# A change to a kernel

A Trainium2 kernel in raw Bass. Each change is traced through the code before it is run; then its result is given, and at the end why.

## The inputs

From the reference program:

~~~python
kernel_name = 'mk_decoder_postln_d4_seqx_r8_32d529'
~~~

The reference program's inputs, by name, type and shape:

~~~text
x: float32 [4, 256, 128]
ctx_1024: float32 [4, 256, 128]
mask_Bx1xSxS2_ik1: int32 [4, 1, 256, 256]
L0_attn_A_log: float32 [128, 16]
L0_attn_W_xdt: float32 [64, 128]
L0_attn_b_xdt: float32 [64]
L0_attn_W_dt: float32 [128, 64]
L0_attn_b_dt: float32 [128]
L0_attn_W_B: float32 [16, 128]
L0_attn_b_B: float32 [16]
L0_attn_W_C: float32 [16, 128]
L0_attn_b_C: float32 [16]
L0_attn_D: float32 [128]
L0_xattn_Wq: float32 [128, 128]
L0_xattn_bq: float32 [128]
L0_xattn_Wk: float32 [128, 128]
L0_xattn_bk: float32 [128]
L0_xattn_Wv: float32 [128, 128]
L0_xattn_bv: float32 [128]
L0_xattn_Wo: float32 [128, 128]
L0_xattn_bo: float32 [128]
L0_ffn_qw: float32 [128, 128]
L0_ffn_qb: float32 [128]
L0_ffn_kw: float32 [128, 32]
L0_ffn_kb: float32 [32]
L0_ffn_vw: float32 [128, 32]
L0_ffn_vb: float32 [32]
L0_ffn_ow: float32 [128, 128]
L0_ffn_ob: float32 [128]
L0_ffn_gate_w: float32 [128, 8]
L0_ffn_w1: float32 [8, 128, 256]
L0_ffn_w2: float32 [8, 256, 128]
L0_ffn_norm1_w: float32 [128]
L0_ffn_norm2_w: float32 [128]
L1_attn_weight: float32 [2048, 128]
L1_xattn_w_q: float32 [128, 128]
L1_xattn_w_k: float32 [128, 128]
L1_xattn_w_v: float32 [128, 128]
L1_xattn_w_o: float32 [128, 128]
L1_ffn_Wg: float32 [128, 8]
L1_ffn_bg: float32 [8]
L1_ffn_W1: float32 [8, 128, 256]
L1_ffn_b1: float32 [8, 256]
L1_ffn_W2: float32 [8, 256, 128]
L1_ffn_b2: float32 [8, 128]
L2_attn_w_qkv: float32 [128, 384]
L2_attn_b_qkv: float32 [384]
L2_attn_w_out: float32 [128, 128]
L2_attn_b_out: float32 [128]
L2_xattn_adj: float32 [256, 256]
L2_xattn_Wq: float32 [128, 128]
L2_xattn_bq: float32 [128]
L2_xattn_Wk: float32 [128, 128]
L2_xattn_bk: float32 [128]
L2_xattn_Wv: float32 [128, 128]
L2_xattn_bv: float32 [128]
L2_xattn_Wo: float32 [128, 128]
L2_xattn_bo: float32 [128]
L2_ffn_gate_w: float32 [8, 128]
L2_ffn_w1: float32 [8, 512, 128]
L2_ffn_w2: float32 [8, 128, 512]
L2_ffn_w3: float32 [8, 512, 128]
L3_attn_Wq: float32 [128, 1024]
L3_attn_Wk: float32 [128, 1024]
L3_attn_Wv: float32 [128, 1024]
L3_attn_Wo: float32 [1024, 128]
L3_attn_Kq: float32 [16, 64, 64]
L3_attn_Kk: float32 [16, 64, 64]
L3_xattn_Wq: float32 [128, 128]
L3_xattn_Wkv: float32 [16, 128]
L3_xattn_Wc: float32 [128, 128]
L3_ffn_Wr: float32 [128, 8]
L3_ffn_br: float32 [8]
L3_ffn_W1: float32 [8, 128, 256]
L3_ffn_b1: float32 [8, 256]
L3_ffn_W2: float32 [8, 256, 128]
L3_ffn_b2: float32 [8, 128]
~~~

## The kernel

This version passes the check below. Parts that the changes do not touch are left out, as marked.

~~~python
from contextlib import ExitStack
import concourse.bass as bass
from concourse import mybir
B, S, D = 4, 256, 128
NH, DH = 16, 8
NT = B * S
TPB = S // 128
NTT = NT // 128
NE = 8
SCALE = float(DH) ** -0.5
NEG = -1e30
CAPACITY = int(1.25 * NT * 2 / NE)
LN_EPS = 1e-5
RMS_EPS = 1e-6
NSTATE, DT_RANK = 16, 64
# ... lines 16 to 20 left out
NPAIR = NH // 2
NBUF_P = 8
NBUF_L = 4
NROWS = 3
LEAD = 3
SLOT_HEAD = [s // 2 + NPAIR * (s % 2) for s in range(NH)]
CROSS = (0, 3, 5)
SELF_WIDE = 2
CAUSAL = 4
MASKED = 5
GATHERED = 6
SUBLAYERS = [("mamba", 0), ("attn", 0), ("attn", 1), ("moe", 0), ("attn", 2), ("attn", 3), ("moe", 1),
             ("attn", 4), ("attn", 5), ("moe", 2), ("linear", 0), ("attn", 6), ("moe", 3)]
SUB_OF = {x: s for s, x in enumerate(SUBLAYERS)}
LAST = len(SUBLAYERS) - 1
MOE_F = (256, 256, 512, 256)
def finish_steps(s, b):
    steps = [("STAT", s, b)]
# ... lines 39 to 44 left out
def spread(main, side):
    out, n = [], len(main)
    for i, steps in enumerate(main):
        out += steps
        out += side[i * len(side) // n:(i + 1) * len(side) // n]
    return out
def gates_after(s, b):
    return [("GATE", SUBLAYERS[s + 1][1], b)] if s < LAST and SUBLAYERS[s + 1][0] == "moe" else []
def finish(s, b):
    return finish_steps(s, b) + gates_after(s, b)
def project(a, b):
    steps = []
# ... lines 57 to 78 left out
def attention_run(layers, before):
# ... lines 80 to 83 left out
    for n, (a, b) in enumerate(order):
        now = NPAIR * n
        for i in range(NPAIR):
            put(now + i, 0, [("P2", a, b, i)])
            at = now - NPAIR + i - LEAD
# ... lines 89 to 120 left out
    flat = [lanes[0] + lanes[1] + lanes[2] + lanes[3] for lanes in slots]
    last = NPAIR * len(order)
    out = values(SELF_WIDE, 0) if layers[0] == SELF_WIDE else []
# ... lines 124 to 145 stand in the diff
    for c in range(2):
        out += spread([[("MB", n, c), ("MC", n, c)] for n in range(NSTATE)], side)
        side = [("MY", 0)] + finish(0, 0) + [("MY", 1)] + finish(0, 1) + start
    return out, {b: [("MY", b)] + finish(0, b) for b in (2, 3)}
def linear_steps(before):
    s = SUB_OF[("linear", 0)]
    out = [("LC", w, i) for i in range(2) for w in range(2)]
    units = [(b, half) for b in range(B) for half in range(2)]
    parts = [(w, b, t, half) for b, half in units for t in range(TPB) for w in range(2)]
    waiting = []
    for i in range(len(parts) + 6):
        if i % 4 == 2 and i >= 6:
            pb, ph = units[(i - 6) // 4]
            for g in range(4 * ph, 4 * ph + 4):
                waiting += [("LA", pb, 2 * g), ("LA", pb, 2 * g + 1)] + ([("LO", pb, g - 1)] if g % 4 else [])
            waiting.append(("LO", pb, 4 * ph + 3))
            if ph:
                waiting += [("LX", pb, t, j) for t in range(TPB) for j in range(2)] + [("LY", pb)] + finish(s, pb)
        if i in (4, 12):
            waiting += before.get(2 + (i > 4), [])
        slots = [[], [], []]
        if i < len(parts):
            w, b, t, half = parts[i]
# ... lines 169 to 183 left out
def schedule():
    out, before = mamba_steps(attention_start([0, 1]))
    run, tail = attention_run([0, 1], before)
    out += run
    for m, layers in ((0, [2, 3]), (1, [4, 5])):
        part, before = experts(m, tail, attention_start(layers))
        out += part
        run, tail = attention_run(layers, before)
        out += run
    part, before = experts(2, tail, [])
    out += part + linear_steps(before) + attention_start([6])
# ... lines 195 to 234 stand in the diff
        res = sb("res", [128, 2, TPB, D])
        stats = sb("stats", [128, TPB, 6])
        mv = sb("mv", [128, 2, TPB, 2])
# ... lines 238 to 250 left out
        msT = sb("msT", [2 * NH, 2, S], bf16)
        P = sb("P", [128, NBUF_P, TPB * S])
        og = sb("og", [128, 2, 4, S])
# ... lines 254 to 260 stand in the diff
        causal_k = sb("causal_k", [128, 128], bf16)
        keep_past = sb("keep_past", [128, S + 128], bf16)
        earlier = sb("earlier", [128, 128])
        ones = sb("ones", [128, 128])
# ... lines 265 to 268 left out
        b2 = sb("b2", [NE, 2, D])
# ... lines 270 to 272 left out
        w2 = sb("w2", [128, NE, 4, D])
# ... lines 274 to 281 left out
        gden = sb("gden", [128, TPB, 1])
        gz = sb("gz", [128, TPB, 1])
        gtmp = sb("gtmp", [128, NE])
# ... lines 285 to 291 stand in the diff
        def carve(*shape, room=None):
            n = 1
            for k in shape:
                n *= k
            base = area[:, :] if room is None else room
            v = base[:, at[0]:at[0] + n]
            at[0] += n
            assert at[0] <= base.shape[1], at[0]
            if len(shape) > 1:
                names = " ".join(f"a{i}" for i in range(len(shape)))
                v = v.rearrange(f"p ({names}) -> p {names}", **{f"a{i}": k for i, k in enumerate(shape)})
            return v
# ... lines 304 to 308 left out
        at[0] = 0
        hs, gc = carve(2, 512, room=w2_room), carve(2, 512, room=w2_room)
        wx_dt, w_dt = carve(DT_RANK, room=w2_room), carve(D, room=w2_room)
        wBC, negA, bBC, vecs = (carve(2, NSTATE, room=w2_room), carve(NSTATE, room=w2_room),
                                carve(2, NSTATE, room=w2_room), carve(4, room=w2_room))
        iota_i = area[:, 0:S].bitcast(i32)
        at[0] = 0
# ... lines 316 to 323 stand in the diff
        at[0] = 0
        lraw_w = carve(2, 8, D)
        lraw_k = carve(2, 8, FD)
        at[0] = 0
        le, lv = carve(3, 8, 2, FD), carve(TPB, NH, HD + 1)
        at[0] = 0
        lf, lo = carve(2, 8, 2, FD, room=w2_room), carve(TPB, NH * HD, room=w2_room)
        loT = og
        at[0] = 0
        ctx_tok = w13[:, 1].rearrange("p e f -> p (e f)")[:, 0:NTT * D].rearrange("p (t d) -> p t d", d=D)
        gq, one_hot, one_hotT, memT = carve(S), carve(2, S), carve(2, S), carve(2, S)
        at[0] = 0
        adj, biasf, unused = carve(2, 2 * S), carve(2, 2, 2 * S), carve(2, S)
        mask = area[:, at[0]:at[0] + 2 * 4 * S].bitcast(i32).rearrange("p (b o n) -> p b o n", b=2, o=2)
        at[0] += 2 * 4 * S
        one_col = sb("one_col", [128, 1])
        clipped = sem("clipped")
        lmax_v = sb("lmax", [128, 2, 8])
# ... lines 342 to 347 stand in the diff
        split_done, parts_stored, rows_in = sem("split_done"), sem("parts_stored"), [sem(f"rows_in{i}") for i in range(NROWS)]
        shift_in = [sem(f"shift_in{i}") for i in range(NROWS)]
        mask_more = [sem("mask2_in"), sem("mask3_in")]
        shift_done, bias_sum, biased, z_ones = sem("shift_done"), sem("bias_sum"), sem("biased"), sem("z_ones")
        stat_done, rstd_done, norm_done = sem("stat_done"), sem("rstd_done"), sem("norm_done")
        dve_chain, act_chain, pool_chain = sem("dve_chain"), sem("act_chain"), sem("pool_chain")
# ... lines 354 to 359 stand in the diff
        unit = {(st[1], st[2]): i for i, st in enumerate(units)}
        exps = [(st, p) for st in steps if st[0] == "P2" for p in range(2)]
        exp_no = {(*st[1:3], st[3] + NPAIR * p): i + 1 for i, (st, p) in enumerate(exps)}
        def weighs(n):
            (_, a, b, i), p = exps[n]
            return ("ZV", b, i + NPAIR * p) if a == SELF_WIDE else ("PV", a, b, i // 2)
        def last_scores(n):
# ... lines 367 to 372 stand in the diff
            eng.wait_ge(read[st[0]], banks_of(st) * count[st])
        def full(eng, st):
            eng.wait_ge(filled[st[0]], banks_of(st) * count[st])
# ... lines 376 to 381 left out
        def _(sp):
            def load(dst, name, to):
                sp.dma_start(dst, I[name]).then_inc(to, 16)
# ... lines 385 to 402 left out
            for st in steps:
                if st[0] == "SPLIT":
                    n = unit[st[1:]]
                    sp.wait_ge(split_done, n + 1)
                    if n >= 2:
                        sp.wait_ge(rows_in[(n - 2) % NROWS], 192 * ((n - 2) // NROWS + 1))
                    sp.dma_start(scratch[n % 2].rearrange("q k p t -> p (q k) t"),
                                 parts[:, n % 2].rearrange("p q k t -> p (q k) t")).then_inc(parts_stored, 16)
                elif st[0] == "ROWS":
                    n = unit[st[1:]]
                    sp.wait_ge(parts_stored, 16 * (n + 1))
                    if n >= NROWS:
                        full(sp, last_scores(n - NROWS))
                    else:
                        sp.wait_ge(consts, 1)
                    for row, np_, *firsts in PART_RUNS:
                        for q, rows in enumerate((QR, KR)):
                            part = scratch[n % 2, q, firsts[q]:firsts[q] + np_].rearrange("k (d h) t -> (k d) h t", d=DH)
                            for p in range(2):
                                to = rows[64 * p + DH * row:64 * p + DH * (row + np_), n % NROWS, :, :]
                                sp.dma_start(to, part[:, NPAIR * p:NPAIR * (p + 1), :]).then_inc(rows_in[n % NROWS], 16)
                elif st[0] == "SHIFT":
                    n = unit[st[1:]]
                    finished(sp, ("MT", *st[1:]))
                    for part in range(2):
# ... lines 428 to 433 stand in the diff
                    load(w1[:, :, 0:256], "w1_0", moe_in)
                    load(w2[:, :, 0:2, :], "w2_0", moe_in)
                elif st == ("BIAS", 0, 0):
# ... lines 437 to 439 left out
                elif st[0] == "BIAS" and st[2] == 1 and st[1] < 2:
                    b = st[1]
                    sp.wait_ge(bias_sum, count[st])
                    load(mask[:, b], f"mask{b + 2}", mask_more[b])
                elif st == ("MO", 0, 1, NE - 1):
                    full(sp, st)
                    load(w1[:, :, 0:256], "w1_1", moe_in)
# ... lines 447 to 453 stand in the diff
                elif st == ("MO", 2, 1, NE - 1):
                    full(sp, st)
                    load(lw[:, 2, :], "lin_v", lin_in)
# ... lines 457 to 468 left out
                elif st[0] == "NORM" and st[1] == LAST:
                    b = st[2]
                    sp.wait_ge(norm_done, count[st])
                    sp.dma_start(out[b].rearrange("(t p) d -> p t d", p=128),
                                 x_tok[:, TPB * b:TPB * (b + 1), :]).then_inc(out_done, 16)
            sp.wait_ge(out_done, 16 * B)
        def wide_sum(b):
            return og[:, unit[(SELF_WIDE, b)] % 2, 0, :].rearrange("p (t d) -> p t d", d=D)
# ... lines 477 to 480 left out
        def _(pe):
            def src(a, b):
# ... lines 483 to 485 left out
            def wait_x(s, b):
                if s:
                    finished(pe, ("XT", s - 1, b))
            pe.wait_ge(consts_pool, 1)
            pe.wait_ge(mamba_in, 16 * N_MAMBA)
            for st in steps:
# ... lines 492 to 500 stand in the diff
                if k == "DT":
                    last = nc.tensor.matmul(bk[0:DT_RANK, :], wx_dt[:, :], xT[:, 512 * st[1]:512 * (st[1] + 1)], start=True, stop=True)
                elif k == "DZ":
                    finished(pe, ("DT", st[1]))
# ... lines 505 to 513 left out
                elif k == "XT":
                    _, s, b = st
                    pe.wait_ge(norm_done, count[("NORM", s, b)])
                    for t in range(TPB):
                        last = nc.tensor.transpose(bk[:, t * 128:(t + 1) * 128], x_tok[:, TPB * b + t, :], ident[:, :])
                elif k == "GQ":
                    b = st[1]
                    wait_x(SUB_OF[("attn", GATHERED)], b)
# ... lines 522 to 611 left out
                elif k == "ZV":
# ... lines 613 to 616 left out
                    pe.wait_ge(read["P2"], e)
# ... lines 618 to 636 left out
                elif k == "GATE":
                    _, m, b = st
                    wait_x(SUB_OF[("moe", m)], b)
# ... lines 640 to 673 stand in the diff
                    for h in range(8):
                        last = nc.tensor.matmul(bk[:, h * FD:(h + 1) * FD], lraw_w[64 * i:64 * i + 64, w, h, :], lraw_k[64 * i:64 * i + 64, w, h, :], start=True, stop=True)
                elif k == "LV":
                    _, b, t, half = st
                    last = nc.tensor.matmul(bk[:, :], xT[:, b * S + t * 128:b * S + (t + 1) * 128], lw[:, 2, half * 512:(half + 1) * 512], start=True, stop=True)
                elif k == "LF":
                    _, w, b, t, half = st
                    wait_x(SUB_OF[("linear", 0)], b)
                    finished(pe, ("LC", w, half))
                    last = nc.tensor.matmul(bk[:, :], xT[:, b * S + t * 128:b * S + (t + 1) * 128], lw[:, w, half * 512:(half + 1) * 512], start=True, stop=True)
                elif k == "LT":
                    _, w, b, t, half, i = st
                    pe.wait_ge(clipped, count[("LK", w, b, t, half)])
# ... lines 687 to 694 left out
                elif k == "LO":
# ... lines 696 to 698 left out
                    for t in range(TPB):
                        for j in range(2):
                            h, to = 2 * g + j, (2 * t + j) * 66
                            for i in range(t + 1):
                                last = nc.tensor.matmul(bk[:, to:to + HD + 1], P[:, (count[("LA", b, h)] - 1) % NBUF_L, (t + i) * 128:(t + i + 1) * 128],
                                                        lv[:, i, h, :], start=(i == 0), stop=(i == t))
# ... lines 705 to 718 left out
        def _(act):
            chain = [0]
            def link(ins):
                chain[0] += 1
                ins.then_inc(act_chain, 1)
                act.wait_ge(act_chain, chain[0])
# ... lines 725 to 727 left out
            for st in steps:
                k = st[0]
                bk = psum(st) if k in POOL_OF else None
                if k == "DT":
                    full(act, st)
                    nc.scalar.activation(xdt[0:DT_RANK, 512 * st[1]:512 * (st[1] + 1)], bk[0:DT_RANK, :], ACT.Identity,
                                         bias=vecs[0:DT_RANK, 2:3]).then_inc(read[k], 1)
# ... lines 735 to 761 left out
                elif k == "GT":
                    full(act, st)
                    nc.scalar.copy(one_hotT.rearrange("p m s -> p (m s)"), bk[:, :]).then_inc(read[k], 1)
                elif k == "GM":
                    b = st[1]
                    full(act, st)
                    nc.scalar.copy(memT[:, b % 2, :], bk[:, 0:S]).then_inc(read[k], 1)
                elif k == "QK":
# ... lines 770 to 777 left out
                    nc.scalar.activation(qk32[:, n % 2, 1, :], bk[:, S:2 * S], ACT.Identity, bias=bqk[:, a, 1:2]).then_inc(read[k], 1)
                elif k == "Z":
# ... lines 780 to 785 left out
                    nc.scalar.copy(Z[:, b % 2, i // 4, 4 * (i % 4):4 * (i % 4) + 4, 0:D], bk[:, :].rearrange("p (h d) -> p h d", d=D)).then_inc(read[k], 1)
                elif k == "MT":
# ... lines 788 to 790 left out
                    if n >= 2:
                        act.wait_ge(shift_in[(n - 2) % NROWS], 64 * ((n - 2) // NROWS + 1))
                    nc.scalar.copy(msT[:, n % 2, :], bk[0:2 * NH, 0:S]).then_inc(read[k], 1)
# ... lines 794 to 799 stand in the diff
                        if e > NBUF_P:
                            full(act, weighs(e - 1 - NBUF_P))
                        act.wait_ge(filled[k], e)
                        if st[1] == MASKED:
                            act.wait_ge(biased, e - exp_no[(MASKED, 0, 0)] + 1)
                        nc.scalar.activation(P[:, (e - 1) % NBUF_P, 0:width], psum(st, p)[:, 0:width], ACT.Exp, scale=SCALE).then_inc(read[k], 1)
                elif k == "PV":
# ... lines 807 to 811 left out
                    elif n >= 2:
                        act.wait_ge(stat_done, stat_no[("STAT", SUB_OF[("attn", SELF_WIDE)], units[n - 2][2])])
                    nc.scalar.copy(og[:, n % 2, g, :], bk[:, 0:S]).then_inc(read[k], 1)
                elif k == "OX":
                    _, a, b = st
                    full(act, st)
                    if count[st] > 1:
                        act.wait_ge(filled["Y"], count[st] - 1)
                    nc.scalar.copy(oT[:, :], bk[:, 0:S]).then_inc(read[k], 1)
                elif k == "GATE":
                    _, m, b = st
                    act.wait_ge(top_done, count[st])
                    flat = gw[:, :, :].rearrange("p t e -> p (t e)")
# ... lines 825 to 832 stand in the diff
                    if m == 2:
                        i = count[("MG", m, c, e, f)]
                        if i > 2:
# ... lines 836 to 848 stand in the diff
                    nc.scalar.copy(lw[:, w, i * 512:(i + 1) * 512], bk[:, :]).then_inc(read[k], 1)
                elif k == "LV":
                    _, b, t, half = st
# ... lines 852 to 856 left out
                    nc.scalar.copy(lv[:, t, 8 * half:8 * half + 8, 0:HD], bk[:, :].rearrange("p (h d) -> p h d", d=HD)).then_inc(read[k], 1)
                elif k == "LF":
                    i = count[st]
                    act.wait_ge(read[k], i)
                    if i > 3:
                        act.wait_ge(filled["LT"], 2 * (i - 3))
                    nc.scalar.activation(le[:, (i - 1) % 3].rearrange("p h a f -> p (h a f)"), lf[:, (i - 1) % 2].rearrange("p h a f -> p (h a f)"), ACT.Exp).then_inc(lexp_done, 1)
                elif k == "LT":
                    _, w, b, t, half, i = st
# ... lines 866 to 869 left out
                    nc.scalar.copy(featT[:, w, h:h + 4, t * 128:(t + 1) * 128], bk[:, :].rearrange("p (h s) -> p h s", h=4)).then_inc(read[k], 1)
                elif k == "LX":
# ... lines 872 to 875 left out
                    nc.scalar.copy(loT[:, t, 2 * i:2 * i + 2, :].rearrange("p a b -> p (a b)"), bk[:, :]).then_inc(read[k], 1)
        @block.gpsimd
        def _(pool):
            chain = [0]
            def link(ins):
                chain[0] += 1
                ins.then_inc(pool_chain, 1)
                pool.wait_ge(pool_chain, chain[0])
# ... lines 884 to 952 left out
        def _(dve):
            chain = [0]
            def link(ins):
                chain[0] += 1
                ins.then_inc(dve_chain, 1)
                dve.wait_ge(dve_chain, chain[0])
# ... lines 959 to 983 left out
            for st in steps:
# ... lines 985 to 992 left out
                elif k == "MB":
# ... lines 994 to 996 left out
                    V_.scalar_tensor_tensor(out=bu[:, (i - 1) % 2, :], in0=bk[:, :], scalar=bBC[:, 0, n:n + 1], in1=dtu[:, 512 * c:512 * (c + 1)],
                                            op0=ALU.add, op1=ALU.mult).then_inc(read[k], 1)
                    dve.wait_ge(read[k], i)
                    dve.wait_ge(abar_done, i)
                    for b in range(2):
                        part = slice(b * S, (b + 1) * S)
                        last = V_.tensor_tensor_scan(hs[:, (i - 1) % 2, part], abar[:, (i - 1) % 2, part], bu[:, (i - 1) % 2, part], 0.0, ALU.mult, ALU.add)
                        if b == 0:
                            last.then_inc(dve_chain, 1)
                            chain[0] += 1
                    last.then_inc(scan_done, 1)
                elif k == "MC":
# ... lines 1009 to 1012 left out
                    dve.wait_ge(dve_chain, chain[0])
                    if i > 2:
                        dve.wait_ge(yacc_done, i - 2)
                    V_.scalar_tensor_tensor(out=gc[:, (i - 1) % 2, :], in0=bk[:, :], scalar=bBC[:, 1, n:n + 1], in1=hs[:, (i - 1) % 2, :],
                                            op0=ALU.add, op1=ALU.mult).then_inc(read[k], 1)
                elif k == "MY":
# ... lines 1019 to 1022 left out
                    V_.tensor_tensor(yacc[:, c], yacc[:, c], xT[:, c], ALU.add).then_inc(state_out, 1)
                elif k == "STAT":
                    _, s, b = st
                    kind, a = SUBLAYERS[s]
                    r, x = res[:, b % 2], x_tok[:, TPB * b:TPB * (b + 1), :]
                    if kind == "mamba":
# ... lines 1029 to 1034 stand in the diff
                        src = None
                    if src:
                        full(dve, src)
                        y = psum(src)[:, 0:S].rearrange("p (t d) -> p t d", t=TPB)
                        if kind == "mamba":
                            V_.tensor_copy(r, y).then_inc(read[src[0]], 1)
                        else:
                            V_.tensor_tensor(r, y, x, ALU.add).then_inc(read[src[0]], 1)
                        finished(dve, src)
# ... lines 1044 to 1051 stand in the diff
                    dve.wait_ge(rstd_done, stat_no[("STAT", s, b)])
                    for t in range(TPB):
                        link(V_.scalar_tensor_tensor(out=res[:, b % 2, t, :], in0=res[:, b % 2, t, :], scalar=rstd[:, b % 2, t:t + 1], in1=norm_w[:, 1, :],
                                                     op0=ALU.mult, op1=ALU.mult))
                    link(V_.tensor_tensor(res[:, b % 2], res[:, b % 2], x_before[:, TPB * b:TPB * (b + 1), :], ALU.add))
                    statistics(res[:, b % 2], b, False)
                elif k == "NORM":
                    _, s, b = st
                    dve.wait_ge(rstd_done, stat_no[("STAT2" if SUBLAYERS[s] == ("moe", 0) else "STAT", s, b)])
                    if SUBLAYERS[s] == ("attn", 1):
                        link(V_.tensor_copy(x_before[:, TPB * b:TPB * (b + 1), :], x_tok[:, TPB * b:TPB * (b + 1), :]))
                    for t in range(TPB):
# ... lines 1064 to 1068 left out
                        if t < TPB - 1:
                            last.then_inc(dve_chain, 1)
                            chain[0] += 1
                    last.then_inc(norm_done, 1)
                    dve.wait_ge(norm_done, count[st])
                    dve.wait_ge(dve_chain, chain[0])
# ... lines 1075 to 1084 left out
                elif k == "SM":
                    _, a, b, i = st
                    for p in range(2):
                        sc = psum(st, p)
                        to = mx[:, unit[(a, b)] % 2, :, i + NPAIR * p]
# ... lines 1090 to 1121 left out
                elif k == "ZV":
# ... lines 1123 to 1126 left out
                    for t in range(TPB):
                        to = wide_sum(b)[:, t, :]
# ... lines 1129 to 1157 left out
                elif k == "BIAS":
# ... lines 1159 to 1165 left out
                    to = biasf[:, b % 2, way]
# ... lines 1167 to 1169 left out
                elif k == "GATE":
# ... lines 1171 to 1173 left out
                    V_.tensor_tensor(logits[:, :, :], lg, gate_b[:, m:m + 1, :].to_broadcast([128, TPB, NE]), ALU.add).then_inc(read[k], 1)
# ... lines 1175 to 1182 left out
                    else:
                        V_.tensor_tensor(gw[:, :, :], top[:, :, :], top[:, :, 0:1].to_broadcast([128, TPB, 8]), ALU.subtract).then_inc(top_done, 1)
                    dve.wait_ge(gate_exp, count[st])
# ... lines 1186 to 1196 left out
                    for t in range(TPB):
# ... lines 1198 to 1201 left out
                        if m == 0:
                            ch = chosen[:, TPB * b + t, :]
                            link(V_.tensor_scalar(ch, iota[:, 0:NE], top_atf[:, t, 0:1], None, ALU.is_equal))
                            link(V_.scalar_tensor_tensor(out=ch, in0=iota[:, 0:NE], scalar=top_atf[:, t, 1:2], in1=ch, op0=ALU.is_equal, op1=ALU.add))
# ... lines 1206 to 1246 stand in the diff
                    f = bk[:, :].rearrange("p (h f) -> p h f", f=FD)
                    link(V_.reduce_max(lmax_v[:, 0, :], f, AX.X))
                    link(V_.tensor_reduce(lmax_v[:, 1, :], f, AX.X, ALU.min))
# ... lines 1250 to 1252 left out
                    V_.scalar_tensor_tensor(out=lf[:, (i - 1) % 2, :, 1, :], in0=f, scalar=-1.0, in1=lmax_v[:, 1, :].unsqueeze(2).to_broadcast([128, 8, FD]),
                                            op0=ALU.mult, op1=ALU.add).then_inc(read[k], 1)
# ... lines 1255 to 1266 left out
                elif k == "LA":
# ... lines 1268 to 1270 left out
                    if i > 4:
                        dve.wait_ge(filled["LO"], (i - 5) // 2 + 1)
                    V_.tensor_tensor(P[:, (i - 1) % NBUF_L, 0:S + 128], bk[:, 0:S + 128], keep_past[:, :], ALU.mult).then_inc(read[k], 1)
# ... lines 1274 to 1290 left out
def kernel(**inputs):
# ... lines 1292 to 1315 left out
    bias = [
# ... lines 1317 to 1324 left out
    bias = np.stack([np.stack(x) for x in bias])
# ... lines 1326 to 1340 left out
    def up(a):
        return a.transpose(1, 0, 2)
    def down(a):
# ... lines 1344 to 1370 left out
    }
    arrays = {k: np.ascontiguousarray(v) for k, v in arrays.items()}
    nc = bacc.Bacc("TRN2", target_bir_lowering=False, num_devices=1)
# ... lines 1374 to 1379 stand in the diff
~~~

## The check

Each version is built for the chip and then run in the instruction-level simulator with its race detector on. The run must end, and the outputs must be finite and agree with the reference within bounds. A version can fail by a data race, a semaphore race, a deadlock, NaN or inf, wrong values, a read of memory that it has not written, or a refusal by the build. The simulator fills memory that was never written with NaN and refuses most reads of bytes that still belong to an earlier tile. The race detector takes semaphore waits and drains, with what follows from them, as order. Queue order serves between TensorE's matmuls and transposes, except in the row-tile case below; on another engine it does not order a compute instruction's write after an earlier compute instruction's read, whatever the distance. It also counts as data races, when nothing orders them, two engines on one PSUM bank and 32-partition quadrant, reads included; two matmuls from different row tiles of one tiling mode into one bank and quadrant; and two Pool instructions in which different Q7 cores both read or both write the same 16 partitions, the cores being counted from each operand's start partition. A wait on an engine's compute instruction covers its earlier compute instructions. Most reads of SBUF or PSUM bytes last written under another tensor's name are refused, padding included.

## Change 1, to the kernel above

~~~diff
--- before.py
+++ after.py
@@ -124,22 +124,42 @@
     return out + [x for slot in flat[:last] for x in slot], [x for slot in flat[last:] for x in slot]
 def moe_chunk(m, c):
     nf = MOE_F[m] // 128
-    main = []
-    for e in range(NE):
-        for f in range(nf):
-            main.append([("MH", m, c, e, f)] + ([("MG", m, c, e, f)] if m == 2 else []))
-            if f == nf - 1 and e:
-                main.append([("MO", m, c, e - 1)])
-    return main + [[("MO", m, c, NE - 1)]]
+    late = 2 if m != 2 else 0
+    units = [(e, f) for e in range(NE) for f in range(nf)]
+    main = [[("XG", m, c, 0), ("XG", m, c, 1)] if m == 2 else []]
+    for i in range(len(units) + late + 2):
+        step = []
+        if i < len(units):
+            e, f = units[i]
+            step += [("MH", m, c, e, f)] + ([("MG", m, c, e, f)] if m == 2 else [])
+            if m == 2 and f == nf - 1 and e + 2 < NE:
+                step.append(("XG", m, c, e + 2))
+        if m != 2 and 0 <= i - late < len(units):
+            step.append(("HG", m, c, *units[i - late]))
+        if 0 <= i - late - 2 < len(units) and units[i - late - 2][1] == nf - 1:
+            step.append(("MO", m, c, units[i - late - 2][0]))
+        main.append(step)
+    return main + [[("MO", m, c, NE - 1)]] if ("MO", m, c, NE - 1) not in main[-1] else main
+def gate_rows(m, c):
+    return ([("RANK", m, c)] if m == 0 else []) + [("GB", m, c)]
 def experts(m, pending, start):
     s = SUB_OF[("moe", m)]
-    bias = [[("GB", m, c), ("BI", m, c)] if m in (1, 3) else [] for c in range(2)]
-    if m == 0:
-        out = pending + [("RANK", m)] + spread(moe_chunk(m, 0), [])
-    else:
-        out = bias[0] + spread(moe_chunk(m, 0), pending)
-    out += [("STAT", s, 0), ("STAT", s, 1)] + bias[1]
-    return out + spread(moe_chunk(m, 1), finish(s, 0)[1:] + finish(s, 1)[1:] + start), {b: finish(s, b) for b in (2, 3)}
+    ends = [i for i, st in enumerate(pending) if st[0] == "PV"][-1] + 1
+    out = pending[:ends] + gate_rows(m, 0) + [("GL", m, 0, k) for k in range(4)] + [("BI", m, 0)]
+    main = moe_chunk(m, 0)
+    half = len(main) // 2
+    out += spread(main[:half], pending[ends:] + gate_rows(m, 1))
+    out += spread(main[half:], [])
+    at = {}
+    for k in range(4):
+        scaled = ("XG", m, 0, 2 * k + 1) if m == 2 else ("HG", m, 0, 2 * k + 1, MOE_F[m] // 128 - 1)
+        at[k] = max(out.index(scaled), out.index(("GB", m, 1))) + 1
+    for k in (3, 2, 1, 0):
+        out.insert(at[k], ("GL", m, 1, k))
+    out += [("YC", m, 0), ("BI", m, 1)]
+    done = [("YT", m, 0)] + finish(s, 0)[:1] + [("YT", m, 1)] + finish(s, 1)[:1]
+    out += spread(moe_chunk(m, 1), done + finish(s, 0)[1:] + finish(s, 1)[1:] + start)
+    return out, {b: ([("YC", m, 1)] if b == 2 else []) + [("YT", m, b)] + finish(s, b) for b in (2, 3)}
 def mamba_steps(start):
     out = [("DT", 0), ("DT", 1), ("DZ", 0), ("DZ", 1)]
     side = []
@@ -195,40 +215,42 @@
     run, tail = attention_run([6], {})
     part, before = experts(3, run and tail, [])
     return out + run + part + before[2] + before[3]
-BANKS = {"max": 3, "exp": 3, "misc": 2}
+RINGS = {"max": (0, 1, 2), "exp": (3, 4, 5), "misc": (6, 7), "up": (3, 4), "down": (5,)}
 WIDE_STEPS = {"SM": 2, "P2": 2}
 USES = {
-    "max": ("SM", "ZV", "MO", "BI", "LF", "LO"),
-    "exp": ("P2", "MH", "MG", "LA", "MB", "MC"),
+    "max": ("SM", "ZV", "MG", "LF", "LO"),
+    "exp": ("P2", "LA", "MB", "MC"),
+    "up": ("MH",),
+    "down": ("BI",),
     "misc": ("QK", "V", "Z", "MT", "OT", "OX", "Y", "XT", "GATE", "RANK", "GB", "DT", "DZ", "MY",
-             "GQ", "GS", "GT", "GM", "LC", "LV", "LT", "LX", "LY", "PV"),
+             "GQ", "GS", "GT", "GM", "LC", "LV", "LT", "LX", "LY", "PV", "YT"),
 }
 POOL_OF = {k: p for p, ks in USES.items() for k in ks}
 def banks_of(st):
     return WIDE_STEPS.get(st[0], 1)
-def decoder(nc, I, scratch, out):
+def decoder(nc, I, scratch, gate_rows_out, out):
     fp32, bf16, u32, i32 = mybir.dt.float32, mybir.dt.bfloat16, mybir.dt.uint32, mybir.dt.int32
     ALU, ACT, AX = mybir.AluOpType, mybir.ActivationFunctionType, mybir.AxisListType
     steps = schedule()
-    count, seen, turn, turns, bank_steps = {}, {}, {}, {p: 0 for p in BANKS}, {p: [] for p in BANKS}
+    count, seen, place, held, turns, latest = {}, {}, {}, {}, {p: 0 for p in RINGS}, {}
     for st in steps:
         seen[st[0]] = seen.get(st[0], 0) + 1
         count[st] = seen[st[0]]
         if st[0] in POOL_OF:
             p = POOL_OF[st[0]]
-            turn[st] = turns[p]
-            turns[p] += banks_of(st)
-            bank_steps[p] += [(st, j) for j in range(banks_of(st))]
+            for j in range(banks_of(st)):
+                at = RINGS[p][turns[p] % len(RINGS[p])]
+                turns[p] += 1
+                place[st, j], held[st, j] = at, latest.get(at)
+                latest[at] = (st, j)
     with ExitStack() as ctx:
         def sb(name, shape, dt=fp32):
             return ctx.enter_context(nc.sbuf_tensor(name, shape, dt))
         def sem(name):
             return ctx.enter_context(nc.semaphore(name))
-        bank = {p: [ctx.enter_context(nc.psum_tensor(f"bank_{p}{i}", [128, 512], fp32)) for i in range(n)]
-                for p, n in BANKS.items()}
+        bank = [ctx.enter_context(nc.psum_tensor(f"bank{i}", [128, 512], fp32)) for i in range(8)]
         def psum(st, j=0):
-            p = POOL_OF[st[0]]
-            return bank[p][(turn[st] + j) % BANKS[p]]
+            return bank[place[st, j]]
         x_tok = sb("x_tok", [128, NTT, D])
         xT = sb("xT", [128, NT])
         ctxT = sb("ctxT", [128, NT])
@@ -254,7 +276,7 @@
         rden = sb("rden", [128, TPB, NH])
         o = sb("o", [128, TPB, D])
         oT = sb("oT", [128, S])
-        acc = sb("acc", [128, 4, D])
+        yT = sb("yT", [128, 512])
         ident = sb("ident", [128, 128])
         identb = sb("identb", [128, 128], bf16)
         causal_q = sb("causal_q", [128, 128], bf16)
@@ -285,7 +307,8 @@
         gates = sb("gates", [128, NTT, NE])
         chosen = sb("chosen", [128, NTT, NE])
         prefix = sb("prefix", [128, NTT, NE])
-        gT = sb("gT", [NE, 512])
+        gT = sb("gT", [NE, 2, 512])
+        gb = P
         AREA = 9344
         area = sb("area", [128, AREA])
         at = [0]
@@ -316,8 +339,10 @@
         ZW = D + 2
         Z = carve(2, TPB, NH, ZW)
         at[0] = 0
-        hT = carve(2, 4, 512)
+        hT = carve(8, 512)
         gated = carve(2, 512)
+        xg = carve(2, 512)
+        at[0] -= 1024
         x_before = area[:, AREA - NTT * D:AREA].rearrange("p (t d) -> p t d", d=D)
         at[0] += 64
         lw = carve(4, 1024)
@@ -342,6 +367,7 @@
         lden = sb("lden", [128, 2, NH])
         filled = {k: sem(f"{k}_filled") for k in POOL_OF}
         read = {k: sem(f"{k}_read") for k in POOL_OF}
+        filled["MO"] = sem("MO_filled")
         consts, consts_pool = sem("consts"), sem("consts_pool")
         ctx_in, wide_in = sem("ctx_in"), sem("wide_in")
         loaded, mamba_in, moe_in, mask_in, lin_in = sem("loaded"), sem("mamba_in"), sem("moe_in"), sem("mask_in"), sem("lin_in")
@@ -354,6 +380,7 @@
         dz_act, dz_dve, abar_done, scan_done, yacc_done, state_out = (
             sem("dz_act"), sem("dz_dve"), sem("abar_done"), sem("scan_done"), sem("yacc_done"), sem("state_out"))
         top_done, gate_exp, gates_done, ranked = sem("top_done"), sem("gate_exp"), sem("gates_done"), sem("ranked")
+        rows_stored, gb_in, scaled = sem("rows_stored"), [sem(f"gb_in{k}") for k in range(4)], sem("scaled")
         lexp_done, lsum_done, lfeat_done, out_done = (
             sem("lexp_done"), sem("lsum_done"), sem("lfeat_done"), sem("out_done"))
         units = [st for st in steps if st[0] == "QK"]
@@ -367,6 +394,18 @@
             return ("P2", units[n][1], units[n][2], NPAIR - 1)
         STATS = [st for st in steps if st[0] in ("STAT", "STAT2")]
         stat_no = {st: i + 1 for i, st in enumerate(STATS)}
+        BEFORE_MOE = {0: 1, 1: 3, 2: 5, 3: 6}
+        scalings = [st for st in steps if st[0] in ("HG", "XG")]
+        scale_no = {st: i + 1 for i, st in enumerate(scalings)}
+        def slot_of(m, e, f):
+            return (e * (MOE_F[m] // 128) + f) % 8
+        def scaled_by(eng, m, c, e):
+            eng.wait_ge(scaled, scale_no[("XG", m, c, e) if m == 2 else ("HG", m, c, e, MOE_F[m] // 128 - 1)])
+        def slot_free(eng, m, c, e, f):
+            nf = MOE_F[m] // 128
+            before = c * NE * nf + e * nf + f - 8
+            if before >= 0:
+                full(eng, ("MO", m, before // (NE * nf), before // nf % NE))
         def x_from(s, b):
             return ("XT", s - 1, b) if s else None
         def finished(eng, st):
@@ -428,6 +467,20 @@
                         for p in range(2):
                             row, of = 64 * p + SHIFT_ROW + part, NH * part + NPAIR * p
                             sp.dma_start(QR[row:row + 1, n % NROWS, :, :], msT[of:of + NPAIR, n % 2, :]).then_inc(shift_in[n % NROWS], 16)
+                elif st[0] == "GB":
+                    _, m, c = st
+                    finished(sp, st)
+                    sp.dma_start(gate_rows_out[c], gT[:, c, :]).then_inc(rows_stored, 16)
+                elif st[0] == "GL":
+                    _, m, c, k = st
+                    if c == 0 and k == 0:
+                        full(sp, ("PV", BEFORE_MOE[m], B - 1, 3))
+                        sp.wait_ge(rows_stored, 16 * count[("GB", m, 0)])
+                    elif k == 0:
+                        sp.wait_ge(rows_stored, 16 * count[("GB", m, 1)])
+                    if c:
+                        scaled_by(sp, m, 0, 2 * k + 1)
+                    sp.dma_start(gb[:, 2 * k:2 * k + 2, :], gate_rows_out[c:c + 1, 2 * k:2 * k + 2, :].to_broadcast([128, 2, 512])).then_inc(gb_in[k], 16)
                 elif st == ("MY", B - 1):
                     full(sp, st)
                     load(wide_w, "wide_w", wide_in)
@@ -447,7 +500,6 @@
                     load(w2[:, :, 0:2, :], "w2_1", moe_in)
                 elif st == ("MO", 1, 1, NE - 1):
                     full(sp, st)
-                    finished(sp, st)
                     load(w1[:, :, :], "w1_2", moe_in)
                     load(w3[:, :, :], "w3_2", moe_in)
                     load(w2[:, :, :, :], "w2_2", moe_in)
@@ -492,9 +544,8 @@
                 k = st[0]
                 if k in POOL_OF:
                     for j in range(banks_of(st)):
-                        before = turn[st] + j - BANKS[POOL_OF[k]]
-                        if before >= 0:
-                            old, nth = bank_steps[POOL_OF[k]][before]
+                        if held[st, j]:
+                            old, nth = held[st, j]
                             pe.wait_ge(read[old[0]], banks_of(old) * (count[old] - 1) + nth + 1)
                     bk = psum(st)
                 last = None
@@ -640,34 +691,50 @@
                     for t in range(TPB):
                         last = nc.tensor.matmul(bk[:, t * NE:(t + 1) * NE], xT[:, b * S + t * 128:b * S + (t + 1) * 128], gate_w[:, m, :], start=True, stop=True)
                 elif k == "RANK":
-                    pe.wait_ge(gates_done, count[("GATE", 0, B - 1)])
-                    flat = chosen[:, :, :].rearrange("p t e -> p (t e)")
-                    nc.tensor.matmul(bk[:, 0:NTT * NE], earlier[:, :], flat, start=True, stop=True)
-                    last = nc.tensor.matmul(bk[:, NTT * NE:2 * NTT * NE], ones[:, :], flat, start=True, stop=True)
+                    _, m, c = st
+                    pe.wait_ge(gates_done, count[("GATE", 0, 2 * c + 1)])
+                    flat = chosen[:, 4 * c:4 * c + 4, :].rearrange("p t e -> p (t e)")
+                    nc.tensor.matmul(bk[:, 0:4 * NE], earlier[:, :], flat, start=True, stop=True)
+                    last = nc.tensor.matmul(bk[:, 4 * NE:8 * NE], ones[:, :], flat, start=True, stop=True)
                 elif k == "GB":
                     _, m, c = st
-                    pe.wait_ge(gates_done, count[("GATE", m, 2 * c + 1)])
+                    if m == 0:
+                        pe.wait_ge(ranked, c + 1)
+                    else:
+                        pe.wait_ge(gates_done, count[("GATE", m, 2 * c + 1)])
                     for t in range(4):
                         last = nc.tensor.matmul(bk[0:NE, t * 128:(t + 1) * 128], gates[:, 4 * c + t, :], ident[:, :], start=True, stop=True)
                 elif k == "BI":
                     _, m, c = st
-                    finished(pe, ("GB", m, c))
-                    for t in range(4):
-                        last = nc.tensor.matmul(bk[:, t * 128:(t + 1) * 128], gT[:, t * 128:(t + 1) * 128], b2[:, m // 2, :], start=True, stop=True)
+                    if m in (1, 3):
+                        finished(pe, ("GB", m, c))
+                        nc.tensor.matmul(bk[:, :], b2[:, m // 2, :], gT[:, c, :], start=True, stop=False, skip_group_check=True)
                 elif k in ("MH", "MG"):
                     _, m, c, e, f = st
                     if c == 0 and e == 0 and f == 0:
                         pe.wait_ge(moe_in, 16 * MOE_LOADS[m])
+                    if k == "MG":
+                        pe.wait_ge(scaled, scale_no[("XG", m, c, e)])
                     w = w1 if k == "MH" else w3
-                    last = nc.tensor.matmul(bk[:, :], w[:, e, f * 128:(f + 1) * 128], xT[:, 512 * c:512 * (c + 1)], start=True, stop=True)
+                    x = xT[:, 512 * c:512 * (c + 1)] if k == "MH" else xg[:, e % 2, :]
+                    last = nc.tensor.matmul(bk[:, :], w[:, e, f * 128:(f + 1) * 128], x, start=True, stop=True)
                 elif k == "MO":
                     _, m, c, e = st
                     nf = MOE_F[m] // 128
-                    finished(pe, ("MG" if m == 2 else "MH", m, c, e, nf - 1))
-                    for t in range(4):
-                        for f in range(nf):
-                            last = nc.tensor.matmul(bk[:, t * 128:(t + 1) * 128], hT[:, e % 2, f, t * 128:(t + 1) * 128], w2[:, e, f, :],
-                                                    start=(f == 0), stop=(f == nf - 1))
+                    y = psum(("BI", m, c))
+                    if m == 2:
+                        finished(pe, ("MG", m, c, e, nf - 1))
+                    else:
+                        pe.wait_ge(scaled, scale_no[("HG", m, c, e, nf - 1)])
+                    for f in range(nf):
+                        last = nc.tensor.matmul(y[:, :], w2[:, e, f, :], hT[:, slot_of(m, e, f), :],
+                                                start=(m in (0, 2) and e == 0 and f == 0), stop=(e == NE - 1 and f == nf - 1), skip_group_check=True)
+                elif k == "YT":
+                    _, m, b = st
+                    finished(pe, ("BI", m, b // 2))
+                    for t in range(TPB):
+                        at = (b % 2) * S + t * 128
+                        last = nc.tensor.transpose(bk[:, t * 128:(t + 1) * 128], yT[:, at:at + 128], ident[:, :])
                 elif k == "LC":
                     _, w, i = st
                     pe.wait_ge(lin_in, 16 * N_LIN)
@@ -794,6 +861,8 @@
                 elif k == "P2":
                     if st[2:] == (0, 0) and SUBLAYERS[SUB_OF[("attn", st[1])] - 1][0] == "linear":
                         full(act, ("LO", B - 1, 7))
+                    if st[2:] == (0, 0) and st[1] in (SELF_WIDE, CAUSAL):
+                        scaled_by(act, st[1] // 2 - 1, 1, NE - 1)
                     width = S + 128 if st[1] == CAUSAL else 2 * S
                     for p in range(2):
                         e = head_no(st, p)
@@ -825,8 +894,12 @@
                     nc.scalar.activation(gs[:, :, :].rearrange("p t e -> p (t e)"), flat, ACT.Exp,
                                          scale=(-1.0, 0.2, 1.0, 1.0)[m]).then_inc(gate_exp, 1)
                 elif k == "GB":
-                    full(act, st)
-                    nc.scalar.copy(gT[:, :], bk[0:NE, :]).then_inc(read[k], 1)
+                    _, m, c = st
+                    full(act, st)
+                    if m:
+                        act.wait_ge(rows_stored, 16 * count[("GB", m - 1, c)])
+                        full(act, ("MO", m - 1, c, NE - 1))
+                    nc.scalar.copy(gT[:, c, :], bk[0:NE, :]).then_inc(read[k], 1)
                 elif k == "MH":
                     _, m, c, e, f = st
                     full(act, st)
@@ -836,13 +909,19 @@
                             act.wait_ge(read["MG"], i - 2)
                         nc.scalar.activation(gated[:, (i - 1) % 2, :], bk[:, :], ACT.Silu).then_inc(read[k], 1)
                     else:
-                        if f == 0 and count[("MO", m, c, e)] > 2:
-                            act.wait_ge(filled["MO"], count[("MO", m, c, e)] - 2)
+                        slot_free(act, m, c, e, f)
+                        to = hT[:, slot_of(m, e, f), :]
                         if m == 0:
-                            nc.scalar.activation(hT[:, e % 2, f, :], bk[:, :], ACT.Gelu).then_inc(read[k], 1)
+                            nc.scalar.activation(to, bk[:, :], ACT.Gelu).then_inc(read[k], 1)
                         else:
-                            nc.scalar.activation(hT[:, e % 2, f, :], bk[:, :], ACT.Gelu if m == 1 else ACT.Relu,
+                            nc.scalar.activation(to, bk[:, :], ACT.Gelu if m == 1 else ACT.Relu,
                                                  bias=b1[:, m // 2, e, f:f + 1]).then_inc(read[k], 1)
+                elif k == "YC":
+                    _, m, c = st
+                    full(act, ("MO", m, c, NE - 1))
+                    if (m, c) != (0, 0):
+                        full(act, ("YT", m - 1 + c, 2 * (1 - c) + 1))
+                    nc.scalar.copy(yT[:, :], psum(("BI", m, c))[:, :]).then_inc(read["BI"], 1)
                 elif k == "LC":
                     _, w, i = st
                     full(act, st)
@@ -1029,6 +1108,8 @@
                         src = ("MY", b)
                     elif kind == "linear":
                         src = ("LY", b)
+                    elif kind == "moe":
+                        src = ("YT", a, b)
                     elif kind == "attn" and a != SELF_WIDE:
                         src = ("Y", a, b)
                     else:
@@ -1044,8 +1125,7 @@
                         if kind == "attn" and a not in (3, GATHERED):
                             link(V_.tensor_tensor(r, r, bvo[:, a, 1:2, :].to_broadcast([128, TPB, D]), ALU.add))
                     else:
-                        y = acc[:, (b % 2) * TPB:(b % 2 + 1) * TPB, :] if kind == "moe" else wide_sum(b)
-                        link(V_.tensor_tensor(r, y, x, ALU.add))
+                        link(V_.tensor_tensor(r, wide_sum(b), x, ALU.add))
                     statistics(r, b, (kind, a) in (("attn", 1), ("moe", 0)))
                 elif k == "STAT2":
                     _, s, b = st
@@ -1206,41 +1286,39 @@
                     V_.tensor_copy(gtmp[:, :], gtmp[:, :]).then_inc(gates_done, 1)
                     dve.wait_ge(gates_done, count[st])
                 elif k == "RANK":
+                    _, m, c = st
                     full(dve, st)
-                    sums = bk[:, NTT * NE:2 * NTT * NE].rearrange("p (t e) -> p t e", e=NE)
-                    link(V_.memset(prefix[:, 0, :], 0.0))
-                    for t in range(1, NTT):
-                        link(V_.tensor_tensor(prefix[:, t, :], sums[:, t - 1, :], prefix[:, t - 1, :], ALU.add))
-                    V_.tensor_tensor(prefix[:, :, :], bk[:, 0:NTT * NE].rearrange("p (t e) -> p t e", e=NE), prefix[:, :, :], ALU.add).then_inc(read[k], 1)
+                    sums = bk[:, 4 * NE:8 * NE].rearrange("p (t e) -> p t e", e=NE)
+                    if c == 0:
+                        link(V_.memset(prefix[:, 0, :], 0.0))
+                    for t in range(4 * c + 1, 4 * c + 4 + (c == 0)):
+                        link(V_.tensor_tensor(prefix[:, t, :], sums[:, t - 1 - 4 * c, :], prefix[:, t - 1, :], ALU.add))
+                    now = slice(4 * c, 4 * c + 4)
+                    V_.tensor_tensor(prefix[:, now, :], bk[:, 0:4 * NE].rearrange("p (t e) -> p t e", e=NE), prefix[:, now, :], ALU.add).then_inc(read[k], 1)
                     finished(dve, st)
-                    link(V_.scalar_tensor_tensor(out=gates[:, :, :], in0=prefix[:, :, :], scalar=float(CAPACITY), in1=gates[:, :, :], op0=ALU.is_lt, op1=ALU.mult))
-                elif k == "BI":
-                    full(dve, st)
-                    V_.tensor_copy(acc[:, :, :], bk[:, :].rearrange("p (t d) -> p t d", d=D)).then_inc(read[k], 1)
-                    finished(dve, st)
+                    V_.scalar_tensor_tensor(out=gates[:, now, :], in0=prefix[:, now, :], scalar=float(CAPACITY), in1=gates[:, now, :], op0=ALU.is_lt, op1=ALU.mult).then_inc(ranked, 1)
+                elif k == "XG":
+                    _, m, c, e = st
+                    dve.wait_ge(gb_in[e // 2], 16 * (2 * m + c + 1))
+                    if e < 2:
+                        for b in (2 * c, 2 * c + 1):
+                            finished(dve, ("XT", SUB_OF[("moe", m)] - 1, b))
+                    if c or e >= 2:
+                        full(dve, ("MG", m, c if e >= 2 else 0, (e - 2) % NE, MOE_F[m] // 128 - 1))
+                    V_.tensor_tensor(xg[:, e % 2, :], xT[:, 512 * c:512 * (c + 1)], gb[:, e, :], ALU.mult).then_inc(scaled, 1)
+                elif k == "HG":
+                    _, m, c, e, f = st
+                    finished(dve, ("MH", m, c, e, f))
+                    if f == 0:
+                        dve.wait_ge(gb_in[e // 2], 16 * (2 * m + c + 1))
+                    to = hT[:, slot_of(m, e, f), :]
+                    V_.tensor_tensor(to, to, gb[:, e, :], ALU.mult).then_inc(scaled, 1)
                 elif k == "MG":
                     _, m, c, e, f = st
                     full(dve, st)
                     finished(dve, ("MH", m, c, e, f))
-                    if f == 0 and count[("MO", m, c, e)] > 2:
-                        dve.wait_ge(filled["MO"], count[("MO", m, c, e)] - 2)
-                    V_.tensor_tensor(hT[:, e % 2, f, :], bk[:, :], gated[:, (count[st] - 1) % 2, :], ALU.mult).then_inc(read[k], 1)
-                elif k == "MO":
-                    _, m, c, e = st
-                    full(dve, st)
-                    for t in range(4):
-                        g = gates[:, 4 * c + t, e:e + 1]
-                        y = bk[:, t * 128:(t + 1) * 128]
-                        if e == 0 and m in (0, 2):
-                            last = V_.tensor_scalar(acc[:, t, :], y, g, None, ALU.mult)
-                        else:
-                            last = V_.scalar_tensor_tensor(out=acc[:, t, :], in0=y, scalar=g, in1=acc[:, t, :], op0=ALU.mult, op1=ALU.add)
-                        if t < 3:
-                            last.then_inc(dve_chain, 1)
-                            chain[0] += 1
-                    last.then_inc(read[k], 1)
-                    finished(dve, st)
-                    dve.wait_ge(dve_chain, chain[0])
+                    slot_free(dve, m, c, e, f)
+                    V_.tensor_tensor(hT[:, slot_of(m, e, f), :], bk[:, :], gated[:, (count[st] - 1) % 2, :], ALU.mult).then_inc(read[k], 1)
                 elif k == "LF":
                     i = count[st]
                     full(dve, st)
@@ -1374,6 +1452,7 @@
     ins = {k: nc.dram_tensor(f"in_{k}", a.shape, mybir.dt.from_np(a.dtype), kind="ExternalInput").ap() for k, a in arrays.items()}
     scratch = nc.dram_tensor("split_parts", (2, 2, 3, 128, S), mybir.dt.bfloat16, kind="Internal").ap()
     out = nc.dram_tensor("out", (B, S, D), mybir.dt.float32, kind="ExternalOutput").ap()
-    decoder(nc, ins, scratch, out)
+    gate_rows_out = nc.dram_tensor("gate_rows", (2, NE, 512), mybir.dt.float32, kind="Internal").ap()
+    decoder(nc, ins, scratch, gate_rows_out, out)
     r = run(nc, [{f"in_{k}": a for k, a in arrays.items()}], core_ids=[0])
     return r.results[0]["out"]
~~~

### Trace

1. Hunks in diff order.
   - `moe_chunk`/`experts`: new steps XG, HG, GL, YC and YT; RANK per chunk; `before[2]` begins with `("YC", m, 1)`.
   - `RINGS`: max 0-2, exp 3-5, misc 6-7, up 3-4, down 5. BI holds bank 5. `held` records the last user of each physical bank.
   - `yT` replaces `acc`; `gT` becomes [8,2,512]; `gb = P`; hT has 8 slots; xg overlaps lw.
   - Semaphores `filled["MO"]`, `rows_stored`, `gb_in[4]`, `scaled`, `ranked`.
   - SP: store gate rows, broadcast them back.
   - PE: the held wait, RANK halves, GB, BI, MH/MG, MO accumulating in BI's bank, YT.
   - ACT: P2 waits `scaled`; GB copy, MH, YC.
   - DVE: STAT takes YT; RANK, XG, HG, MG; MO scaling removed.
   - A DRAM tensor `gate_rows` is added.

2. Carving. hT takes 8*512 = 4096, gated ends at 5120, xg ends at 6144, then `at[0] -= 1024` returns to 5120. With the 64 pad, lw is 5184..9280, below 9344, so lw[0] shares columns with xg. Does LC overwrite xg early? LC's ACT copy waits for its matmul, and PE earlier waited `scaled` for every MG, so XG writes and MG reads precede it. In moe 2 the old mask (3584..5632) meets xg. XG waits `gb_in`, which follows `full(sp, ("PV", 5, 3, 3))`, which follows the biased exponentials. Both are ordered.

3. The gate rows. GB(0,0) has count 1, and its store brings `rows_stored` to 16. GL(0,0,0) waits 16. GB(0,1) stores to 32, and GL(0,1,0) waits 32. Each store is waited on before the next is issued. For m >= 1 ACT rewrites gT only after `rows_stored` and `full(MO, m-1, c, 7)`, which also shows the earlier broadcast reads finished. For `gb_in[k]`, c=0 of moe 0 waits 16 and c=1 waits 32. The second DMA waits `scaled_by(m, 0, 2k+1)`, whose HG or XG waited the first 16. Two DMAs never share that semaphore in flight.

4. P reused as gb. [128,8,512] matches eight experts of 512. The first overwrite follows the last PV, and P2(2,0,0) and P2(4,0,0) wait `scaled` for moe 0 and moe 1. After moe 2, LA waits its matmul, behind MGs that waited `scaled`. Closed.

5. hT slots. With nf=2, unit i=8 gives before=0, so MH waits MO(m,0,0), listed at i=5. Unit 16 (c=1, e=0) has before=8 and waits MO(m,0,4). The last, unit 31, has before=23, giving c=1, e=3, listed earlier. HG(i) trails MH(i) by two steps, and MO waits its `scaled`. With nf=4, MG of unit 8 waits MO(2,0,0), listed at i=5. No cycle here.

6. Accumulation. MO uses `start` only for m in (0,2), e=0, f=0; for m in (1,3) BI's matmul starts the group. Bank 5 has no other step inside a chunk, since MH has 3 and 4. The Trainium skill's PSUM page says a `first_mm` clears its whole bank's bits in the written quadrants; only one start occurs per chunk, so sums survive. BI for m=0 leaves `last` None. The line that raises `filled` is left out; nothing printed waits `full` on BI.

7. Release of bank 5. YC is the only increment of `read["BI"]`: `nc.scalar.copy(yT[:, :], ...).then_inc(read["BI"], 1)`. YC(m,0) is listed before BI(m,1), so the second chunk gets its bank. YC(m,1), however, is not at the end of `experts`; it is in the returned dictionary: `{b: ([("YC", m, 1)] if b == 2 else []) + ...`. For m = 0 and 1 the following attention run places it. Does a bank-5 user come earlier?

8. The exp ring is counted. Mamba: MB and MC, 16*2 each, 64 turns. Attention 0 and 1: 2 layers * 4 batches * 8 pairs * 2 banks = 128, total 192. 192 % 3 = 0, so P2(2,0,0) takes banks 3 and 4, and P2(2,0,1) takes 5 and 3. Attention 2 and 3 add 128, total 320. 320 % 3 = 2, so P2(4,0,0), j=0, takes bank 5. MH and BI use their own rings and add no turns here.

9. The wait there. `latest[5]` is BI(1,1), count 4. PE does `pe.wait_ge(read["BI"], 1*(4-1)+0+1)` = 4. The increments are YC(0,0), YC(0,1), YC(1,0), YC(1,1), so the fourth must be YC(1,1).

10. Where YC(1,1) stands. `part` ends with chunk 1 and the start steps, then `attention_run([4, 5], before)`. Its loop first does `put(now + i, 0, [("P2", a, b, i)])`, with now=0 and i=0: slot 0, lane 0. `flat` lists lane 0 first, and the return is `out + [x for slot in flat[:last] ...]`, where `out` is [] for layer 4. No prefix carries `before`. The placement of `before` is in left-out lines; anything added after that first put follows P2(4,0,0). Only a put into slot 0, lane 0 in the four lines ahead of the loop would precede it.

11. ACT's side. At P2(4,0,0) it waits `scaled`, which is reachable, then `act.wait_ge(filled[k], e)` for this P2. PE cannot issue it, since bank 5 is held. YC(1,1) is later in ACT's in-order stream. PE waits for ACT, and ACT for PE. At moe 0 the same hold falls on P2(2,0,1), so even an early insertion in slot 0 saves only that run. The old MO was read by DVE inside its chunk and left no such hold.

12. Remaining places. YC(0,1) waits YT(0,1), and YC(1,0) waits YT(0,3): right indices. In linear, `before` enters `waiting` at i=4, ahead of LA at i=6. XG(e+2) waits MG(e). RANK's c=1 reads `prefix[:,4]`, written at c=0 because the range ends at 4+1. These close.

13. Weighing. Buffers, rows and semaphore values hold together. The fault met first is the bank-5 hold released by a YC listed after the P2 that needs the bank, a cycle that depends on program order alone and not on timing. The remaining doubt is the left-out placement of `before`. Forecast: the engines stop in a deadlock at the start of an attention run after an expert layer.

Verdict before the run: it deadlocks (chance of passing: 36 in 100).

### Result

The version deadlocked.

~~~text
DeadlockException: Deadlock detected!
simulate(): machine quiescent with 19 timeline(s) still parked — deadlock:
  core 0 I-10087: parked on SemWait { wait: SyncWait { sync_type: semaphore, id: 106, ant_name: Some("P2_filled"), wait_mode: sem_ge_imm, wait_value: Some(257), wait_reg: None }, receive_overhead_ns: 8 }
  core 0 I-12303: parked on SemWait { wait: SyncWait { sync_type: semaphore, id: 197, ant_name: Some("stat_done"), wait_mode: sem_ge_imm, wait_value: Some(31), wait_reg: None }, receive_overhead_ns: 35 }
  core 0 I-15286: parked on SemWait { wait: SyncWait { sync_type: semaphore, id: 101, ant_name: Some("SM_filled"), wait_mode: sem_ge_imm, wait_value: Some(279), wait_reg: None }, receive_overhead_ns: 7 }
[cut]
~~~

## Trying a fix

Steps 7 to 11 found this: `P2_filled` 257 is the first increment of P2(4,0,0), the bank-5 user that needs `read["BI"]` 4 from the later `YC(1,1)`. A repair must list that release before any attention P2; the end of `experts` serves every layer.

~~~diff
--- before.py
+++ after.py
@@ -160,5 +160,6 @@
     done = [("YT", m, 0)] + finish(s, 0)[:1] + [("YT", m, 1)] + finish(s, 1)[:1]
     out += spread(moe_chunk(m, 1), done + finish(s, 0)[1:] + finish(s, 1)[1:] + start)
-    return out, {b: ([("YC", m, 1)] if b == 2 else []) + [("YT", m, b)] + finish(s, b) for b in (2, 3)}
+    out += [("YC", m, 1)]
+    return out, {b: [("YT", m, b)] + finish(s, b) for b in (2, 3)}
 def mamba_steps(start):
     out = [("DT", 0), ("DT", 1), ("DZ", 0), ("DZ", 1)]
~~~

YC(m,1) now follows its last MO and YT(m,1), and precedes P2 and LA, so both of its waits are served by earlier steps and bank 5 is free when needed. Counts of `read["BI"]` are unchanged, and YC(m+1,0) still waits YT(m,3). The remaining risk is a second fault in the attention, linear or later expert sections that the deadlock hid, or a P2 inside the left-out start steps. A pass is more likely than not. Chance of passing: 70 in 100.

The patched version passed the check.

The pass confirms that the listed move ends the deadlock and that no further fault shows in the check; the patched version was not run on a chip. It cures the fault and keeps the accumulating bank. YC(m,1) can no longer interleave with the attention run. "Before any attention P2" is too wide: after moe 0, P2(2,0,0) takes banks 3 and 4. Untested alternative: `"exp": (3, 4)`, a narrower ring.

## Why change 1 failed

A wait must not need an increment that stands later in a stream which that wait blocks. The rule comes from the code's in-order streams. Before the change "max", "exp" and "misc" had separate banks, and DVE read each MO inside its chunk, so no hold on an "exp" bank reached into the attention run. The same program order and semaphores would hang a chip; not run there.

The trace in hindsight. Steps 8 to 11 decided it, and they hold. Step 10 rested on left-out lines for where `before` is put. The result settles that doubt for the run after moe 1: YC comes too late there. It also shows that the run after moe 0 got through, which fits step 11's remark that an insertion in slot 0 would save only that run. The patched version passed, so no second fault was hidden behind the deadlock in this check.

To carry over. When two rings come to share a physical bank, compute which step next takes that bank after each long hold, and check that the releasing read stands, in the releasing engine's stream, before anything there that waits, directly or through other engines, for that step or for a later step of the engine which the hold blocks.
